# A change to a kernel

A Trainium2 kernel in raw Bass. Each change is traced through the code before it is run; then its result is given, and at the end why.

## The inputs

The reference program's inputs, by name, type and shape:

~~~text
x: float32 [3125, 128]
src: int32 [100000]
dst: int32 [100000]
edge_type_8: int32 [100000]
edge_weight1: float32 [100000, 1]
L0_gnn_W1l: float32 [128, 128]
L0_gnn_b1: float32 [128]
L0_gnn_W1r: float32 [128, 128]
L0_gnn_W2l: float32 [128, 128]
L0_gnn_b2: float32 [128]
L0_gnn_W2r: float32 [128, 128]
L1_gnn_q_w0: float32 [128, 128]
L1_gnn_q_b0: float32 [128]
L1_gnn_k_w0: float32 [128, 128]
L1_gnn_k_b0: float32 [128]
L1_gnn_v_w0: float32 [128, 128]
L1_gnn_v_b0: float32 [128]
L1_gnn_s_w0: float32 [128, 128]
L1_gnn_s_b0: float32 [128]
L1_gnn_q_w1: float32 [128, 128]
L1_gnn_q_b1: float32 [128]
L1_gnn_k_w1: float32 [128, 128]
L1_gnn_k_b1: float32 [128]
L1_gnn_v_w1: float32 [128, 128]
L1_gnn_v_b1: float32 [128]
L1_gnn_s_w1: float32 [128, 128]
L1_gnn_s_b1: float32 [128]
L2_gnn_Wq: float32 [128, 128]
L2_gnn_bq: float32 [128]
L2_gnn_Wk: float32 [128, 128]
L2_gnn_bk: float32 [128]
L2_gnn_Wv: float32 [128, 128]
L2_gnn_bv: float32 [128]
L2_gnn_Wo: float32 [128, 128]
L2_gnn_bo: float32 [128]
L2_gnn_edge_bias: float32 [8, 8]
L2_gnn_W1: float32 [128, 128]
L2_gnn_b1: float32 [128]
L2_gnn_W2: float32 [128, 128]
L2_gnn_b2: float32 [128]
L2_gnn_g1: float32 [128]
L2_gnn_be1: float32 [128]
L2_gnn_g2: float32 [128]
L2_gnn_be2: float32 [128]
L3_gnn_W1: float32 [128, 128]
L3_gnn_b1: float32 [128]
L3_gnn_W2: float32 [128, 128]
L3_gnn_b2: float32 [128]
~~~

## The kernel

This version passes the check below. Parts that the changes do not touch are left out, as marked.

~~~python
from contextlib import ExitStack
import concourse.bass as bass
from concourse import mybir
F32 = mybir.dt.float32
BF16 = mybir.dt.bfloat16
I32 = mybir.dt.int32
U8 = mybir.dt.uint8
ALU = mybir.AluOpType
ACT = mybir.ActivationFunctionType
AX = mybir.AxisListType
P = 128
N = 3125
E = 100000
D = 128
HEADS = 8
CH = D // HEADS
TYPES = 8
NB = 25
NX = N // NB
NP = P
NODES = NP * NB
# ... lines 22 to 24 left out
LOOPS = 28
# ... lines 26 to 29 left out
STEPS = GROUP * GROUPS
# ... lines 31 to 33 left out
LO = 64
HI = NODES // LO
AW = D + 2 * HEADS
PER_BANK = 4
BLOCKS = [(b, min(b + PER_BANK, NB)) for b in range(0, NB, PER_BANK)]
NBLK = len(BLOCKS)
QBUF = 4
LINEAR = 6
BIASES = 17
PIECES = 5
PIECE = NB // PIECES
NEG = -1.0e30
SCALE = CH ** -0.5
EPS = 1e-5
SUM, ATT, MAX = "sum", "att", "max"
KINDS = [SUM, SUM, ATT, ATT, ATT, MAX, MAX]
PASSES = len(KINDS)
# ... lines 51 to 57 stand in the diff
    "graph": [["T_att4"], ["wo4"], [], [], ["T_ffn4"], ["up4"], ["down4"], [], [], []],
    "gin1": [["T_z5"], ["lin5"]],
    "gin2": [["T_z6"], ["lin6"], []],
}
def in_stages(phase):
    n = len(PHASES[phase])
    for slot in range(NBLK + n - 1):
# ... lines 65 to 83 stand in the diff
                    done.append(taken[on_vector])
                    by_vector.append(on_vector)
                at += n
    return plan, done, by_vector
def gnn_kernel(nc, A):
    JOB, TAKEN, BY_VECTOR = job_plan()
    MARK = {}
    NORM = {}
    def job_end(name, b):
        first, n = JOB[name, b]
        return TAKEN[first + n - 1]
    ctx = ExitStack()
    with ctx:
# ... lines 97 to 126 left out
        H = sb("H", [P, NB, D])
        KEEP = sb("KEEP", [P, NB * D])
# ... lines 129 to 133 left out
        W = sb("W", [P, 20, D])
        brow3 = sb("brow3", [3, LINEAR, D], BF16)
        affine = sb("affine", [P, 4, D])
        ebias = sb("ebias", [P, TYPES, HEADS])
        ident = sb("ident", [P, P])
        upper = sb("upper", [HI, HI])
        ones_bf = sb("ones_bf", [3, P], BF16)
# ... lines 141 to 158 left out
        before = sb("before", [P, 1], I32)
# ... lines 160 to 189 left out
        T1 = outs[:, 0:NB * D].rearrange("p (i f) -> p i f", f=D)
        aT = work[:, 0:NODES]
        T2 = work[:, NB * D:2 * NB * D].rearrange("p (i f) -> p i f", f=D)
        KN = KEEP[:, :].rearrange("p (i f) -> p i f", f=D)
# ... lines 194 to 238 left out
        banks_ps = ctx.enter_context(nc.psum_tensor("banks_ps", [P, 4 * 512], F32))
        bank = [banks_ps[:, b * 512:(b + 1) * 512] for b in range(4)]
        pair_ps = ctx.enter_context(nc.psum_tensor("pair_ps", [P, 2 * 512], F32))
        hist_ps, flag_ps = pair_ps[:, 0:512], pair_ps[:, 512:1024]
        cin_ps = ctx.enter_context(nc.psum_tensor("cin_ps", [P, 512], F32))
        cout_ps = ctx.enter_context(nc.psum_tensor("cout_ps", [P, 512], F32))
# ... lines 245 to 247 left out
        LA = [ps[:, 0:HEADS * (GROUP + 1)].rearrange("p (h t) -> p h t", h=HEADS) for ps in (cin_ps, cout_ps)]
        pick_bank = [b[:, 0:3 * D].rearrange("p (a f) -> p a f", a=3)
                     for b in (bank[1], bank[2], bank[3], cin_ps, cout_ps)]
        source_bank = [bank[0][0:NP, u * P:(u + 1) * P] for u in range(RING)] + [hist_ps[0:NP, 0:P]]
        s_x = [sem(f"x_loaded{b}") for b in range(NBLK)]
# ... lines 253 to 260 left out
        s_vec = sem("vec_done")
        s_pe = sem("pe_jobs")
        s_act = sem("act_jobs")
        s_evict = sem("projections_taken")
# ... lines 265 to 307 left out
        s_node = [sem(f"node_rows_landed{b}") for b in range(NBLK)]
# ... lines 309 to 350 left out
        W_ORDER = ["L0_gnn_W1l", "L0_gnn_W1r", "L0_gnn_W2l", "L0_gnn_W2r",
                   "L1_gnn_k_w0", "L1_gnn_v_w0", "L1_gnn_q_w0", "L1_gnn_s_w0",
                   "L1_gnn_k_w1", "L1_gnn_v_w1", "L1_gnn_q_w1", "L1_gnn_s_w1",
                   "L2_gnn_Wk", "L2_gnn_Wv", "L2_gnn_Wq", "L2_gnn_Wo", "L2_gnn_W1", "L2_gnn_W2",
                   "L3_gnn_W1", "L3_gnn_W2"]
        B_ORDER = ["L0_gnn_b1", "L0_gnn_b2", "L2_gnn_bo", "L2_gnn_b2", "L3_gnn_b1", "L3_gnn_b2",
# ... lines 357 to 361 left out
        wi = {n: i for i, n in enumerate(W_ORDER)}
        bi = {n: i for i, n in enumerate(B_ORDER)}
# ... lines 364 to 369 left out
        def table_count(k):
            return 16 * NBLK * sum(KINDS[j] != ATT for j in range(k + 1))
        def kvq_stores(b):
            return 3 + 2 * (b == 0) + (b == NBLK - 1)
        def kvq_count(k, b):
            mine = range(b % QBUF, NBLK, QBUF)
            return 16 * (att_number(k) * sum(kvq_stores(i) for i in mine) + sum(kvq_stores(i) for i in mine if i <= b))
        def node_count(k, b):
            return 16 * (BLOCKS[b][1] - BLOCKS[b][0]) * (k + 1)
# ... lines 379 to 382 left out
        def _(v):
            done = [0]
            def step(ins, mark=None):
                done[0] += 1
                ins.then_inc(s_vec, 1)
                v.wait_ge(s_vec, done[0])
                if mark:
                    MARK[mark] = done[0]
# ... lines 391 to 393 left out
            def tiles(a, b):
                return a[0:NP, BLOCKS[b][0]:BLOCKS[b][1], :]
            def spread(a, b, last=D):
                b0, b1 = BLOCKS[b]
                return a[0:NP, b0:b1].unsqueeze(2).to_broadcast([NP, b1 - b0, last])
            roots = {}
            def moments(name, src, b):
                b0, b1 = BLOCKS[b]
                for i in range(b0, b1):
                    ins = v.bn_stats(bn_st[0:NP, i, :], src[0:NP, i, :])
                step(ins)
                for i in range(b0, b1):
                    ins = v.bn_aggr(mean_var[0:NP, i, :], bn_st[0:NP, i, :])
                step(ins)
                step(v.tensor_scalar(var[0:NP, b0:b1], mean_var[0:NP, b0:b1, 1], EPS, None, ALU.add),
                     f"var_{name}_{b}")
                roots[name, b] = len(roots) + 1
            def rectified(src, dst, b):
                for i in range(*BLOCKS[b]):
                    ins = v.tensor_scalar(dst[0:NP, i, :], src[0:NP, i, :], mean_var[0:NP, i, 0:1], 0.0,
                                          ALU.subtract, ALU.max)
                step(ins)
            def inverse_root(name, b):
                b0, b1 = BLOCKS[b]
                v.wait_ge(s_root, roots[name, b])
                step(v.reciprocal(rinv[0:NP, b0:b1], root[0:NP, b0:b1]), f"rinv_{name}_{b}")
            def mapped(name, src, dst, b, row, more, mark=None):
                for i in range(*BLOCKS[b]):
                    ins = v.scalar_tensor_tensor(src[0:NP, i, :], src[0:NP, i, :], mean_var[0:NP, i, 0:1],
# ... lines 423 to 425 left out
                for i in range(*BLOCKS[b]):
                    ins = v.scalar_tensor_tensor(dst[0:NP, i, :], src[0:NP, i, :], rinv[0:NP, i:i + 1], more(i),
# ... lines 428 to 430 left out
            def rank_edges():
                def counted(ins, n):
                    ins.then_inc(s_rank, 1)
# ... lines 434 to 499 left out
            step(v.tensor_scalar(unsorted_i[:, :], flag_ps[:, 301:302], 0.0, None, ALU.is_gt), "order")
# ... lines 501 to 503 left out
            step(v.tensor_copy(dstf, dst_i[:, :]), "ordered")
# ... lines 505 to 509 left out
            step(v.tensor_scalar(fence[:, :], same[:, :], -1.0, -NEG, ALU.add, ALU.mult))
# ... lines 511 to 514 left out
            step(v.tensor_copy(tails[:, 1, :], small[:, 1:2].to_broadcast([P, P])))
            step(v.tensor_copy(tails[:, 0, :], small[:, 3:4].to_broadcast([P, P])), "whole")
            step(v.tensor_tensor(typef, dstf, dstf[:, 0:1].to_broadcast([P, STEPS]), ALU.is_equal))
            step(v.tensor_reduce(small[:, 7:8], typef, AX.X, ALU.add))
            step(v.tensor_copy(small[:, 8:9], part_i[:, :]))
            step(v.tensor_copy(tile_base[:, :], first_i[:, :]))
            step(v.tensor_tensor(head_i[:, :], small[:, 7:8], small[:, 8:9], ALU.add), "heads")
# ... lines 522 to 527 left out
            step(v.tensor_tensor(ahead, by_window, by_window[:, :, 0:1].to_broadcast([P, STEPS // SPAN, SPAN]),
# ... lines 529 to 533 left out
            def plain_group(k, it, s):
# ... lines 535 to 542 left out
                ops = (ALU.mult, ALU.add) if KINDS[k] == SUM else (ALU.add, ALU.max)
                for j in range(GROUP):
# ... lines 545 to 549 left out
                    for i, (u, step_of) in enumerate(picked):
# ... lines 551 to 560 left out
            def one_hot(k, it, s, piece):
                t0, t1 = piece * PIECE, (piece + 1) * PIECE
                for i, (u, _) in enumerate(units(k, s)):
                    if piece == 0:
                        v.wait_ge(s_tile, pick_number(k, it, s) + (i + 1))
                    ins = v.tensor_tensor(hot_src[k][u][:, t0:t1, :],
                                          pick_tile[u].unsqueeze(1).to_broadcast([NP, PIECE, P]),
                                          tile_no[:, t0:t1, :], ALU.is_equal)
                    if piece == PIECES - 1:
                        ins.then_inc(s_onehot, 1)
            def whole_rows(k, it, s):
                for i, (u, j) in enumerate(units(k, s)):
                    v.wait_ge(s_pick, pick_number(k, it, s) + (i + 1))
                    v.tensor_reduce(ring_plain[:, s, j, :], pick_bank[u].rearrange("p a f -> p f a"), AX.X,
                                    ALU.add).then_inc(s_whole, 1)
            def take_apart(k):
                if k in (0, 5):
                    v.wait_ge(s_norm, NBLK if k == 0 else 4 * NBLK)
                else:
                    v.wait_ge(s_act, job_end("lin0" if k == 1 else "lin5", NBLK - 1))
                h3 = H[0:NP, :, :]
                step(v.tensor_copy(tile_no, lo_iota[0:NP, 1:NB + 1].unsqueeze(2).to_broadcast([NP, NB, P])))
# ... lines 583 to 588 left out
            def hots(it, s, part):
# ... lines 590 to 594 left out
                v.tensor_tensor(hot[:, b, :, :],
                                lohi[:, part, bass.ds(first, GROUP)].unsqueeze(2).to_broadcast([P, GROUP, width]),
                                lo_iota[:, 0:width].unsqueeze(1).to_broadcast([P, GROUP, width]),
                                ALU.is_equal).then_inc(s_hot, 1)
            def edge_bias(it, s, part):
# ... lines 600 to 602 left out
                if part == 0:
                    v.tensor_tensor(hot_ty[:, :, :],
                                    typef[:, bass.ds(first, GROUP)].unsqueeze(2).to_broadcast([P, GROUP, TYPES]),
                                    lo_iota[:, 0:TYPES].unsqueeze(1).to_broadcast([P, GROUP, TYPES]),
                                    ALU.is_equal).then_inc(s_bias, 1)
                elif part == 1:
                    v.tensor_tensor(bias_k,
                                    hot_ty.unsqueeze(2).to_broadcast([P, GROUP, HEADS, TYPES]),
                                    ebias[:, :, :].rearrange("p k h -> p h k").unsqueeze(1).to_broadcast(
                                        [P, GROUP, HEADS, TYPES]), ALU.mult).then_inc(s_bias, 1)
                else:
                    v.tensor_reduce(bias[:, bass.ds(first, GROUP), :], bias_k, AX.X, ALU.add).then_inc(s_bias, 1)
            def part_a(k, it, s, g):
                b = s % 2
                n = 0
                def chain(ins):
                    nonlocal n
                    n += 1
                    ins.then_inc(s_att, 1)
# ... lines 622 to 626 left out
                chain(v.copy_predicated(prod, near_late[:, s, :].unsqueeze(2).to_broadcast(wide),
                                        next_q.unsqueeze(1).to_broadcast(wide)))
# ... lines 629 to 631 left out
                chain(v.tensor_reduce(scores, prod.rearrange("p j (h c) -> p j h c", c=CH), AX.X, ALU.add))
                if k == 4:
                    chain(v.tensor_tensor(scores, scores, bias[:, bass.ds(first, GROUP), :], ALU.add))
                v.wait_ge(s_idx, g * 4 + (idx_base[k] + 4))
                chain(v.tensor_tensor_scan(flat(MS[:, s, :, :]), flat(fences[:, s, :, :]),
                                           flat(UA[:, s, 1, :, :]), 0.0, ALU.add, ALU.max))
                chain(v.tensor_tensor(UA[:, s, 0, :, 1:GROUP + 1], MS[:, s, :, 0:GROUP],
                                      fences[:, s, :, 1:GROUP + 1], ALU.add))
                chain(v.tensor_tensor(DE[:, b, :, :, :], UA[:, s, :, :, 1:GROUP + 1],
                                      MS[:, s, :, 1:GROUP + 1].unsqueeze(1).to_broadcast([P, 2, HEADS, GROUP]),
# ... lines 642 to 645 left out
            def part_b(k, it, s, g):
                b = s % 2
                n = 0
                def chain(ins):
                    nonlocal n
                    n += 1
                    ins.then_inc(s_att, 1)
# ... lines 653 to 655 left out
                chain(v.tensor_tensor_scan(flat(LS[:, s, :, :]), flat(LD[:, b, :, :]), flat(LA[b][:, :, :]),
                                           0.0, ALU.mult, ALU.add))
                vals = ring[:, s, :, D:2 * D].rearrange("p j (h c) -> p j h c", c=CH)
                wts = LA[b][:, :, 1:GROUP + 1].rearrange("p h j -> p j h").unsqueeze(3).to_broadcast(
# ... lines 660 to 664 left out
                chain(v.tensor_tensor_scan(OS[b], dB[b], msg[b], 0.0, ALU.mult, ALU.add))
                assert n == B_STEPS
            def carry_scan(k):
                v.wait_ge(s_cin, cin_count(k))
                turned = cin_ps[:, 0:3 * P].rearrange("p (a q) -> p a q", a=3)
                if KINDS[k] == SUM:
                    step(v.tensor_tensor_scan(carT[:, 0, :], whole[:, :], turned[:, 0, :], 0.0, ALU.mult, ALU.add))
                elif KINDS[k] == MAX:
                    step(v.tensor_tensor_scan(carT[:, 0, :], fenceT[:, :], turned[:, 0, :], NEG, ALU.add, ALU.max))
                else:
                    m = carT[:, 1, :]
                    step(v.tensor_tensor_scan(m, fenceT[:, :], turned[:, 1, :], 0.0, ALU.add, ALU.max))
                    step(v.tensor_copy(carE[:, 0, 0:1], fenceT[:, 0:1]))
                    step(v.tensor_tensor(carE[:, 0, 1:P], m[:, 0:P - 1], fenceT[:, 1:P], ALU.add))
# ... lines 679 to 681 left out
                    for i in (0, 2):
                        step(v.tensor_tensor(carT[:, i, :], turned[:, i, :], carE[:, 1, :], ALU.mult))
                        step(v.tensor_tensor_scan(carT[:, i, :], carE[:, 0, :], carT[:, i, :], 0.0,
                                                  ALU.mult, ALU.add))
                for i in (0, 1, 2) if KINDS[k] == ATT else (0,):
                    by_max = KINDS[k] == MAX or i == 1
                    step(v.memset(tails[:, i, 0:1], NEG if by_max else 0.0))
                    step(v.tensor_tensor(tails[:, i, 1:P], carT[:, i, 0:P - 1], (contF if by_max else contT)[:, 1:P],
                                         ALU.add if by_max else ALU.mult), f"carry{k}")
            def join_heads(k):
                v.wait_ge(s_cout, k + 1)
                if KINDS[k] != ATT:
                    v.wait_ge(s_head, 16 * (k + 1))
                    step(v.tensor_tensor(head[:, 0:D], head[:, 0:D], cout_ps[:, 0:D],
                                         ALU.add if KINDS[k] == SUM else ALU.max), f"head{k}")
# ... lines 697 to 709 left out
                more = tails[:, 0, :].rearrange("p (h c) -> p h c", c=CH)
                step(v.tensor_tensor(vals, vals, new.unsqueeze(2).to_broadcast(wide), ALU.mult))
                step(v.tensor_tensor(more, before_o, old.unsqueeze(2).to_broadcast(wide), ALU.mult))
                step(v.tensor_tensor(vals, vals, more, ALU.add))
                step(v.tensor_tensor(dn, dn, new, ALU.mult))
                step(v.tensor_tensor(old, old, before_l[:, :, 0], ALU.mult))
                step(v.tensor_tensor(dn, dn, old, ALU.add))
                step(v.tensor_copy(mx, head_w[:, 0, :]), f"head{k}")
            def finish_setup():
# ... lines 719 to 727 left out
                step(v.tensor_scalar(contF[:, :], contT[:, :], -1.0, -NEG, ALU.add, ALU.mult))
                step(v.tensor_scalar(fenceT[:, :], whole[:, :], -1.0, -NEG, ALU.add, ALU.mult))
# ... lines 730 to 733 left out
                step(v.memset(ones_bf[:, :], 1.0))
            def prepare_weights():
                v.wait_ge(s_weights, 16 * N_WEIGHTS)
                for name in ("L1_gnn_q_w0", "L1_gnn_q_w1", "L2_gnn_Wq"):
                    step(v.tensor_scalar(W[:, wi[name], :], W[:, wi[name], :], SCALE, None, ALU.mult))
                for name in ("L1_gnn_q_b0", "L1_gnn_q_b1", "L2_gnn_bq"):
                    step(v.tensor_scalar(brow[:, bi[name], :], brow[:, bi[name], :], SCALE, None, ALU.mult))
                parts = brow3[0:1, :, :], brow_low[:, 0, :, :], brow_low[:, 1, :, :]
                rest = brow[:, 0:LINEAR, :]
                for i, part in enumerate(parts):
# ... lines 744 to 747 left out
            def run_pass(k):
                if KINDS[k] != ATT:
# ... lines 750 to 753 left out
                    more = [(LOOPS // 2, finish_setup), (LOOPS * 3 // 4, prepare_weights)] if k == 0 else []
                    begin = 1
                    for end, prepare in more + [(LOOPS - 1, None)]:
# ... lines 757 to 765 left out
                else:
# ... lines 767 to 774 left out
                    for i, a in ((1, MS), (2, LS)):
                        step(v.tensor_copy(tails[:, i, :].rearrange("p (h c) -> p h c", c=CH),
                                           a[:, RING - 1, :, GROUP].unsqueeze(2).to_broadcast([P, HEADS, CH])),
# ... lines 778 to 784 left out
            def degrees():
# ... lines 786 to 788 left out
                step(v.tensor_tensor_scan(end_sb[:, :], hist_tmp[:, :], deg_sb[:, :], 0.0, ALU.mult, ALU.add),
# ... lines 790 to 792 left out
                step(v.tensor_scalar(end_sb[:, :], end_sb[:, :], small[0:HI, 4:5], None, ALU.add), "info")
            deg, end, has, per_degree, tmp_n = (info[0:NP, i, :] for i in range(5))
            def node_tables():
                v.wait_ge(s_infold, 32)
                step(v.tensor_scalar(end, end, -1.0, 0.0, ALU.add, ALU.max))
                step(v.tensor_copy(last_i[0:NP, :], end), "last")
# ... lines 799 to 802 left out
            def joined(k, b, name):
                v.wait_ge(s_node[b], node_count(k, b))
                rows3 = tiles(node_rows(k), b)
                weight = per_degree if KINDS[k] == SUM else has
                step(v.tensor_tensor(rows3, rows3, spread(weight, b), ALU.mult),
                     f"{name}_{b}" if KINDS[k] == SUM else None)
                if KINDS[k] == MAX:
                    step(v.tensor_tensor(rows3, rows3, tiles(H, b), ALU.add), f"{name}_{b}")
            def attended(k, b, mark=None):
                b0, b1 = BLOCKS[b]
                v.wait_ge(s_node[b], node_count(k, b))
                rows3 = tiles(node_rows(k), b)
                r3 = rden[0:NP, b0:b1, :]
                dens = rows3[:, :, D + HEADS:AW]
                if k == 4:
                    step(v.tensor_scalar(dens, dens, 1e-16, None, ALU.add))
                step(v.reciprocal(r3, dens))
                step(v.tensor_tensor(r3, r3, spread(has, b, HEADS), ALU.mult))
                vals = rows3[:, :, 0:D].rearrange("p i (h c) -> p i h c", c=CH)
                step(v.tensor_tensor(vals, vals, r3.unsqueeze(3).to_broadcast([NP, b1 - b0, HEADS, CH]), ALU.mult),
                     mark)
            def projected(k, name, b, n_w):
                b0, b1 = BLOCKS[b]
# ... lines 826 to 828 left out
                if used:
                    v.wait_ge(s_kvq[b % QBUF], used)
                for i in range(b0, b1):
                    j = JOB[name, b][0] + i - b0
                    ps = bank[j % 4][0:NP, :]
                    v.wait_ge(s_pe, j + 1)
                    if n_w == 4:
                        v.tensor_tensor(KN[0:NP, i, :], ps[:, 3 * D:4 * D], bias_row[0:NP, 3 * D:4 * D], ALU.add)
# ... lines 837 to 842 stand in the diff
            degrees()
# ... lines 844 to 859 stand in the diff
                    v.wait_ge(s_act, job_end("lin1", b))
                    plus(tiles(XR, b), tiles(T2, b), b)
                    moments("in2", XR, b)
                    rectified(XR, H, b)
                elif stage == 3:
                    inverse_root("in2", b)
            def clear_carries(k, name):
                v.wait_ge(s_evict, job_end(name, NBLK - 1))
# ... lines 868 to 873 left out
            for stage, b in out_last("conv1"):
                if stage == 0:
                    attended(2, b)
                    plus(tiles(node_rows(2), b)[:, :, 0:D], tiles(KN, b), b, f"in3_{b}")
# ... lines 878 to 883 left out
            for stage, b in out_last("conv2"):
                if stage == 3:
                    projected(4, "qkv4", b, 3)
                elif stage == 0:
                    attended(3, b)
                    plus(tiles(XR, b), tiles(KN, b), b)
                    plus(tiles(XR, b), tiles(node_rows(3), b)[:, :, 0:D], b)
                    moments("in4", XR, b)
                    rectified(XR, H, b)
                elif stage == 1:
                    inverse_root("in4", b)
            xr3 = XR[0:NP, :, :]
            step(v.tensor_tensor(xr3, xr3, affine[0:NP, 3, :].unsqueeze(1).to_broadcast([NP, NB, D]), ALU.add))
            clear_carries(4, "qkv4")
            run_pass(4)
            carry_scan(4)
            join_heads(4)
            for stage, b in in_stages("graph"):
# ... lines 902 to 913 stand in the diff
                    moments("h5", XR, b)
                    rectified(XR, H, b)
                elif stage == 9:
                    inverse_root("h5", b)
            run_pass(5)
            carry_scan(5)
            join_heads(5)
            for stage, b in in_stages("gin1"):
# ... lines 922 to 926 left out
            for stage, b in in_stages("gin2"):
                if stage == 0:
                    joined(6, b, "z6")
                elif stage == 2:
                    v.wait_ge(s_act, job_end("lin6", b))
                    plus(tiles(XR, b), tiles(T2, b), b, f"result_{b}")
        @block.scalar
        def _(act):
            scaled = [0]
            def turned(name, b, dst, func=ACT.Copy, **more):
                b0, b1 = BLOCKS[b]
                j = JOB[name, b][0]
                act.wait_ge(s_pe, j + 1)
                act.activation(dst[:, b0 * NP:b1 * NP], bank[j % 4][:, 0:(b1 - b0) * NP], func, **more)\
                    .then_inc(s_act, 1)
            def laid(name, b, dst, func=ACT.Copy):
                b0, b1 = BLOCKS[b]
                j = JOB[name, b][0]
                act.wait_ge(s_pe, j + 1)
# ... lines 946 to 951 stand in the diff
                act.activation(root[0:NP, b0:b1], var[0:NP, b0:b1], ACT.Sqrt).then_inc(s_root, 1)
            def scale_rows(name, b):
                act.wait_ge(s_vec, MARK[f"rinv_{name}_{b}"])
                for i in range(*BLOCKS[b]):
                    ins = act.activation(H[0:NP, i, :], H[0:NP, i, :], ACT.Copy, scale=rinv[0:NP, i:i + 1])
                ins.then_inc(s_norm, 1)
                scaled[0] += 1
                NORM[name, b] = scaled[0]
            def stage_group(k, it, s, far=False):
                first = it * (RING * GROUP) + s * GROUP
                act.copy(near_idx[:, s, 0, :], src_i[:, bass.ds(first, GROUP)]).then_inc(s_idx, 1)
                if KINDS[k] == ATT:
# ... lines 964 to 966 left out
                    act.copy(fences[:, s, :, 1:GROUP + 1],
                             fence[:, bass.ds(first, GROUP)].unsqueeze(1).to_broadcast([P, HEADS, GROUP]))\
                        .then_inc(s_idx, 1)
            def number_tiles(k, it, s):
                n = pick_number(k, it, s)
                for u, j in units(k, s):
                    at = it * (RING * GROUP) + (s * GROUP + j)
                    act.copy(pick_src[u], src_i[:, bass.ds(at, 1)].to_broadcast([P, NP])).then_inc(s_col, 1)
                for i, (u, _) in enumerate(units(k, s)):
                    act.wait_ge(s_across, n + (i + 1))
                    act.activation(pick_tile[u], source_bank[u], ACT.Relu, bias=tile_base[0:NP, 0:1])\
                        .then_inc(s_tile, 1)
            def weigh(k, s, g):
# ... lines 980 to 983 left out
                act.activation(dB[b].rearrange("p (h c t) -> p h c t", h=HEADS, c=CH)[:, :, :, 1:GROUP + 1],
                               DE[:, b, 0, :, :].unsqueeze(2).to_broadcast([P, HEADS, CH, GROUP]), ACT.Exp)\
# ... lines 986 to 999 left out
            def lay_queries(k, it, s, g, far):
# ... lines 1001 to 1006 left out
                else:
# ... lines 1008 to 1010 left out
                    act.copy(prod, window[:, at, 0:D].unsqueeze(1).to_broadcast([P, GROUP, D])).then_inc(s_laid, 1)
            def att_pass(k, far):
# ... lines 1013 to 1015 left out
                act.wait_ge(s_vec, MARK[f"cleared{k}"])
# ... lines 1017 to 1054 left out
            def carry_exps(k):
                act.wait_ge(s_vec, MARK[f"carry_in{k}"])
                act.activation(carE[:, :, :], carE[:, :, :], ACT.Exp).then_inc(s_cexp, 1)
                act.wait_ge(s_vec, MARK[f"head_in{k}"])
                act.activation(head_w[:, 1:3, :], head_w[:, 1:3, :], ACT.Exp).then_inc(s_hexp, 1)
            for stage, b in in_stages("start"):
                if stage == 0:
                    take_root("h0", b)
                elif stage == 1:
                    scale_rows("h0", b)
                else:
# ... lines 1066 to 1084 stand in the diff
                    scale_rows("in2", b)
                elif stage == 4:
                    turned("T_in2", b, aT)
            act.wait_ge(s_vec, MARK["windows"])
            slow = act.value_load(slow_i[0:1, 0:1], min_val=0, max_val=1)
            run_pass(2)
            carry_exps(2)
            for stage, b in in_stages("conv1"):
                if stage == 0:
                    turned("T_in3", b, aT, ACT.Relu)
            run_pass(3)
            carry_exps(3)
            for stage, b in in_stages("conv2"):
                if stage == 0:
                    take_root("in4", b)
                elif stage == 1:
                    scale_rows("in4", b)
                elif stage == 2:
                    turned("T_in4", b, aT)
            run_pass(4)
            carry_exps(4)
# ... lines 1106 to 1121 stand in the diff
                    take_root("h5", b)
                elif stage == 9:
                    scale_rows("h5", b)
            run_pass(5)
            for stage, b in in_stages("gin1"):
                if stage == 0:
                    turned("T_z5", b, aT)
                else:
                    laid("lin5", b, H, ACT.Relu)
            run_pass(6)
            for stage, b in in_stages("gin2"):
                if stage == 0:
                    turned("T_z6", b, aT)
                elif stage == 1:
                    laid("lin6", b, T2)
        @block.tensor
        def _(pe):
            def open_bank(j):
                if j >= 4:
                    pe.wait_ge(s_evict if BY_VECTOR[j - 4] else s_act, TAKEN[j - 4])
                return bank[j % 4]
            def turn(name, b, src):
                b0, b1 = BLOCKS[b]
                ps = open_bank(JOB[name, b][0])
# ... lines 1146 to 1162 stand in the diff
                pe.wait_ge(s_act, job_end(xt_name, b))
                for i in range(b0, b1):
                    ps = open_bank(JOB[name, b][0] + i - b0)
                    pe.matmul(ps[0:NP, 0:n_w * D], aT[:, i * NP:(i + 1) * NP], W[:, w_at:w_at + n_w, :],
                              start=True, stop=True).then_inc(s_pe, 1)
            def carry_turns(k):
                n = 3 if KINDS[k] == ATT else 1
                if KINDS[k] == ATT:
                    pe.wait_ge(s_vec, MARK[f"tails{k}"])
                else:
                    pe.wait_ge(s_agg, agg_base[k] + STEPS)
                for i in range(n):
                    src = tails[:, i, :] if KINDS[k] == ATT else out_plain[:, RING - 1, GROUP - 1, :]
                    ins = pe.transpose(cin_ps[:, i * P:(i + 1) * P], src, ident[:, :])
                ins.then_inc(s_cin, 1)
                pe.wait_ge(s_vec, MARK[f"carry{k}"])
                for i in range(n):
                    ins = pe.transpose(cout_ps[:, i * P:(i + 1) * P], tails[:, i, :], ident[:, :])
                ins.then_inc(s_cout, 1)
            def across(k, it, s):
                for i, (u, _) in enumerate(units(k, s)):
                    pe.wait_ge(s_col, pick_number(k, it, s) + (i + 1))
                    pe.nop(nofuse=True)
                    pe.matmul(source_bank[u], pick_src[u], ident[:, :], start=True, stop=True)\
                        .then_inc(s_across, 1)
            def pick(k, it, s):
                for i, (u, _) in enumerate(units(k, s)):
# ... lines 1190 to 1192 left out
                    for t in range(NB):
                        ins = pe.matmul(pick_bank[u], hot_src[k][u][:, t, :], parts3[:, :, t, :],
                                        start=(t == 0), stop=(t == NB - 1))
                    ins.then_inc(s_pick, 1)
            def count_degrees(k, it, s):
                if k == 0:
                    pe.wait_ge(s_hot, (it * RING + (s + 1)) * 2)
                    for j in range(GROUP):
                        ins = pe.matmul(hist_ps[0:HI, 0:LO], hot_hi[:, s % 2, j, :], hot_lo[:, s % 2, j, :],
                                        start=False, stop=False, skip_group_check=True)
# ... lines 1203 to 1209 stand in the diff
                for s in range(3):
                    count_degrees(k, 0, s)
                pick(k, 1, 0)
                across(k, 1, 2)
                count_degrees(k, 0, 3)
                across(k, 1, 3)
                for it in range(1, last):
                    for s in range(RING):
                        count_degrees(k, it, s)
# ... lines 1219 to 1223 left out
                for s in range(RING):
                    count_degrees(k, last, s)
                    if s + 1 < RING:
                        pick(k, last, s + 1)
            pe.wait_ge(s_const, 7)
            for stage, b in in_stages("start"):
                if stage == 2:
                    pe.wait_ge(s_norm, NORM["h0", b])
                    turn("T_h0", b, H)
            pe.wait_ge(s_vec, MARK["disorder"])
            pe.matmul(flag_ps[:, 301:302], carT[:, 1, :], small[:, 9:10], start=True, stop=True).then_inc(s_order, 1)
            pe.wait_ge(s_vec, MARK["whole"])
            pe.matmul(flag_ps[:, P:2 * P], tails[:, 1, :], ident[:, :], start=True, stop=True)
            pe.matmul(flag_ps[:, 0:P], tails[:, 0, :], ident[:, :], start=True, stop=True).then_inc(s_flagT, 1)
            pe.wait_ge(s_vec, MARK["far"])
            pe.matmul(flag_ps[:, 300:301], carT[:, 1, :], small[:, 5:6], start=True, stop=True).then_inc(s_far, 1)
            pe.matmul(hist_ps[0:HI, 0:LO], zero_bf[:, 0:HI], zero_bf[:, :], start=True, stop=False,
                      skip_group_check=True).then_inc(s_hist, 1)
            pick_rows(0)
            pe.matmul(hist_ps[0:HI, 0:LO], zero_bf[:, 0:HI], zero_bf[:, :], start=False, stop=True,
                      skip_group_check=True).then_inc(s_hist, 1)
            pe.wait_ge(s_vec, MARK["row_totals"])
            pe.matmul(flag_ps[0:HI, 256:257], upper[:, :], end_sb[:, LO - 1:LO], start=True, stop=True)\
                .then_inc(s_off, 1)
# ... lines 1248 to 1270 stand in the diff
                elif stage == 5:
                    project("qkvs2", b, wi["L1_gnn_k_w0"], 4, "T_in2")
            carry_turns(2)
            for stage, b in in_stages("conv1"):
                if stage == 0:
                    pe.wait_ge(s_vec, MARK[f"in3_{b}"])
                    turn("T_in3", b, node_rows(2))
                else:
                    project("qkvs3", b, wi["L1_gnn_k_w1"], 4, "T_in3")
            carry_turns(3)
            for stage, b in in_stages("conv2"):
                if stage == 2:
                    pe.wait_ge(s_norm, NORM["in4", b])
                    turn("T_in4", b, H)
                elif stage == 3:
                    project("qkv4", b, wi["L2_gnn_Wk"], 3, "T_in4")
            carry_turns(4)
            for stage, b in in_stages("graph"):
                if stage == 0:
# ... lines 1290 to 1296 stand in the diff
                elif stage == 5:
                    b0, b1 = BLOCKS[b]
                    ps = open_bank(JOB["up4", b][0])
                    pe.wait_ge(s_act, job_end("T_ffn4", b))
# ... lines 1301 to 1307 stand in the diff
                if stage == 0:
# ... lines 1309 to 1315 stand in the diff
                if stage == 0:
# ... lines 1317 to 1323 stand in the diff
                return a.rearrange("(p i) f -> p i f", i=NB)
            def block_of(a, b):
                return by_part(a)[:, BLOCKS[b][0]:BLOCKS[b][1], :]
            sp.dma_start(XR[NX:NP, :, :], by_part(A["x"])[0:NP - NX, :, :]).then_inc(s_spare, 16)
            for b, (b0, b1) in enumerate(BLOCKS):
                for p0, p1 in ((0, EVEN), (EVEN, NX)):
                    sp.dma_start(XR[p0:p1, b0:b1, :], block_of(A["x"], b)[p0:p1, :, :]).then_inc(s_x[b], 16)
            sp.wait_ge(s_vec, MARK["pads"])
            for dst, name in ((src_i, "src"), (dst_i, "dst"), (type_i, "edge_type_8")):
                by_row = A[name][0:FULL * STEPS].rearrange("(p t) -> p t", t=STEPS)
                for p0, p1 in ((0, EVEN), (EVEN, FULL)):
                    sp.dma_start(dst[p0:p1, :], by_row[p0:p1, :]).then_inc(s_edges, 16)
                sp.dma_start(dst[FULL:FULL + 1, 0:REST], A[name][FULL * STEPS:E].rearrange("(p t) -> p t", p=1))\
                    .then_inc(s_edges, 16)
            row_ends = A["dst"][0:FULL * STEPS].rearrange("(p t) -> p t", t=STEPS)[:, STEPS - 1:STEPS]
# ... lines 1339 to 1341 left out
            for b, (b0, b1) in enumerate(BLOCKS):
                sp.wait_ge(s_norm, NORM["h0", b])
                sp.dma_start(block_of(table[0], b), H[0:NP, b0:b1, :]).then_inc(s_table, 16)
            for i, n in enumerate(W_ORDER):
                sp.dma_start(W[:, i, :], A[n]).then_inc(s_weights, 16)
            for i, n in enumerate(B_ORDER):
                sp.dma_start(brow[:, i, :], A[n].unsqueeze(0)).then_inc(s_weights, 16)
            for i, n in enumerate(AFFINE):
# ... lines 1350 to 1353 left out
            sp.dma_start(colb[:, :], A["L2_gnn_b1"].unsqueeze(1), allow_slow_non_contiguous=True)\
                .then_inc(s_weights, 16)
            def store_rows(k):
                w = AW if KINDS[k] == ATT else D
                dst = rows[KINDS[k]].rearrange("(p t) f -> p (t f)", t=STEPS)
                for it in range(LOOPS):
                    for s in range(RING):
# ... lines 1361 to 1365 left out
                        sp.dma_start(dst[:, g * (GROUP * w):(g + 1) * (GROUP * w)],
                                     slot_out(k, s).rearrange("p j f -> p (j f)")).then_inc(s_store[s], 16)
            def spread_biases(k):
                first, n = bi[FIRST_BIAS[k]], 3 + (k != 4)
                sp.dma_start(bias_row[:, 0:n * D], bias_rows[first * D:(first + n) * D].partition_broadcast(P))\
                    .then_inc(s_brow, 16)
            def store_kvq(k, name):
                at, after = by_part(qtable[k][:, 0:D]), by_part(qtable[k][:, D:2 * D])
                for b, (b0, b1) in enumerate(BLOCKS):
                    rows3 = kvq[:, b % QBUF, 0:b1 - b0, :]
                    queries = rows3[:, :, 2 * D:3 * D]
                    done = s_kvq[b % QBUF]
                    sp.wait_ge(s_evict, job_end(name, b))
                    sp.dma_start(block_of(table[k], b), rows3[:, :, 0:2 * D]).then_inc(done, 16)
# ... lines 1380 to 1386 left out
                    if b == NBLK - 1:
                        sp.dma_start(after[NP - 1:NP, NB - 1, :], queries[NP - 1:NP, b1 - b0 - 1, :])\
                            .then_inc(done, 16)
            def store_linear(k, name):
                for b, (b0, b1) in enumerate(BLOCKS):
                    sp.wait_ge(s_act, job_end(name, b))
                    sp.dma_start(block_of(table[k], b), H[0:NP, b0:b1, :]).then_inc(s_table, 16)
            store_rows(0)
            sp.wait_ge(s_vec, MARK["biases"])
            for i in range(2):
                sp.dma_start(brow3[1 + i:2 + i, :, :], brow_low[:, i, :, :]).then_inc(s_parts, 16)
            sp.dma_start(bias_rows.rearrange("(o n) -> o n", o=1),
                         brow[:, :, :].rearrange("p i f -> p (i f)")).then_inc(s_brows, 16)
            sp.wait_ge(s_vec, MARK["info"])
            for i, a in enumerate((deg_sb, end_sb)):
# ... lines 1402 to 1406 left out
            store_linear(1, "lin0")
# ... lines 1408 to 1418 left out
            for b, (b0, b1) in enumerate(BLOCKS):
                sp.wait_ge(s_norm, NORM["h5", b])
                sp.dma_start(block_of(table[5], b), H[0:NP, b0:b1, :]).then_inc(s_table, 16)
            store_rows(5)
            store_linear(6, "lin5")
            store_rows(6)
            for b, (b0, b1) in enumerate(BLOCKS):
                sp.wait_ge(s_vec, MARK[f"result_{b}"])
                for p0, p1 in ((0, EVEN), (EVEN, NX)):
                    sp.dma_start(block_of(A["out"], b)[p0:p1, :, :], XR[p0:p1, b0:b1, :]).then_inc(s_out, 16)
            sp.wait_ge(s_out, 32 * NBLK)
        @block.gpsimd
        def _(pool):
# ... lines 1432 to 1436 left out
            pool.memset(ident[:, :], 0.0).then_inc(s_zero, 1)
            pool.memset(upper[:, :], 1.0).then_inc(s_zero, 1)
            pool.wait_ge(s_zero, 2)
            pool.affine_select(out=ident[:, :], in_=ident[:, :], compare_op=ALU.not_equal, fill=1.0, base=0,
# ... lines 1441 to 1443 left out
            def fetch(dst, tab, idx, done):
                pool.indirect_dma_start(dst, None, tab, bass.IndirectOffsetOnAxis(ap=idx, axis=0))\
# ... lines 1446 to 1464 left out
            def run_pass(k):
                if KINDS[k] == ATT:
                    for b in range(NBLK - QBUF, NBLK):
# ... lines 1468 to 1493 left out
            def fetch_nodes(k):
                w = AW if KINDS[k] == ATT else D
                if k == 0:
                    pool.wait_ge(s_vec, MARK["heads"])
# ... lines 1498 to 1500 left out
                pool.wait_ge(s_vec, MARK[f"head{k}"])
# ... lines 1502 to 1504 left out
                if k == 0:
                    pool.wait_ge(s_vec, MARK["last"])
                for b, (b0, b1) in enumerate(BLOCKS):
# ... lines 1508 to 1529 left out
            pool.wait_ge(s_vec, MARK["order"])
# ... lines 1531 to 1535 left out
            pool.wait_ge(s_vec, MARK["windows"])
# ... lines 1537 to 1558 left out
~~~

## The check

Each version is built for the chip and then run in the instruction-level simulator with its race detector on. The run must end, and the outputs must be finite and agree with the reference within bounds. A version can fail by a data race, a semaphore race, a deadlock, NaN or inf, wrong values, a read of memory that it has not written, or a refusal by the build. The simulator fills memory that was never written with NaN and refuses most reads of bytes that still belong to an earlier tile.

## Change 1, to the kernel above

~~~diff
--- before.py
+++ after.py
@@ -51,7 +51,9 @@
 PICKS = {0: [1, 1, 1, 1], 1: [1, 1, 1, 1], 5: [2, 1, 1, 1], 6: [2, 1, 1, 1]}
 PHASES = {
     "start": [[], [], ["T_h0"]],
+    "right0": [["xw0"]],
     "sage1": [["T_agg0"], ["lin0"], ["T_h1"]],
+    "right1": [["xw1"]],
     "sage2": [["T_agg1"], ["lin1"], [], [], ["T_in2"], ["qkvs2"]],
     "conv1": [["T_in3"], ["qkvs3"]],
     "conv2": [[], [], ["T_in4"], ["qkv4"]],
@@ -65,19 +67,22 @@
         for stage in reversed(range(n)):
             if 0 <= slot - stage < NBLK:
                 yield stage, slot - stage
+def ordered(phase, *order):
+    for slot in range(NBLK + len(PHASES[phase]) - 1):
+        for stage in order:
+            if 0 <= slot - stage < NBLK:
+                yield stage, slot - stage
 def out_last(phase):
     last = len(PHASES[phase]) - 1
-    for slot in range(NBLK + last):
-        for stage in (*reversed(range(last)), last):
-            if 0 <= slot - stage < NBLK:
-                yield stage, slot - stage
+    return ordered(phase, *reversed(range(last)), last)
 def job_plan():
     plan, at, done, by_vector, taken = {}, 0, [], [], {False: 0, True: 0}
     for phase, stages in PHASES.items():
         for stage, b in in_stages(phase):
             for name in stages[stage]:
-                on_vector = name.startswith("qkv")
-                n = BLOCKS[b][1] - BLOCKS[b][0] if on_vector else 1
+                by_tile = name.startswith("qkv")
+                on_vector = by_tile or name in ("wo4", "down4")
+                n = BLOCKS[b][1] - BLOCKS[b][0] if by_tile else 1
                 plan[name, b] = (at, n)
                 for _ in range(n):
                     taken[on_vector] += 1
@@ -837,6 +842,20 @@
                     v.tensor_tensor(kvq[:, b % QBUF, i - b0, :], ps[:, 0:3 * D], bias_row[0:NP, 0:3 * D],
                                     ALU.add).then_inc(s_evict, 1)
                 v.wait_ge(s_evict, job_end(name, b))
+            def joined_terms(name, right, dst, b):
+                b0, b1 = BLOCKS[b]
+                j = JOB[name, b][0]
+                v.wait_ge(s_act, job_end(right, b))
+                v.wait_ge(s_pe, j + 1)
+                ps = bank[j % 4][0:NP, 0:(b1 - b0) * D].rearrange("p (i f) -> p i f", f=D)
+                step(v.tensor_tensor(tiles(dst, b), ps, tiles(KN, b), ALU.add), f"{name}_{b}")
+            def with_residual(name, dst, residual, b):
+                b0, b1 = BLOCKS[b]
+                j = JOB[name, b][0]
+                v.wait_ge(s_pe, j + 1)
+                ps = bank[j % 4][0:NP, 0:(b1 - b0) * D].rearrange("p (i f) -> p i f", f=D)
+                v.tensor_tensor(tiles(dst, b), ps, tiles(residual, b), ALU.add).then_inc(s_evict, 1)
+                v.wait_ge(s_evict, TAKEN[j])
             def plus(dst, a, b, mark=None):
                 step(v.tensor_tensor(dst, dst, a, ALU.add), mark)
             run_pass(0)
@@ -844,16 +863,20 @@
             carry_scan(0)
             join_heads(0)
             node_tables()
-            for stage, b in in_stages("sage1"):
+            for stage, b in ordered("sage1", 0, 1):
                 if stage == 0:
                     joined(0, b, "agg0")
+                else:
+                    joined_terms("lin0", "xw0", H, b)
             v.wait_ge(s_brows, 16)
             run_pass(1)
             carry_scan(1)
             join_heads(1)
-            for stage, b in out_last("sage2"):
+            for stage, b in ordered("sage2", 4, 3, 2, 0, 5, 1):
                 if stage == 0:
                     joined(1, b, "agg1")
+                elif stage == 1:
+                    joined_terms("lin1", "xw1", T2, b)
                 elif stage == 5:
                     projected(2, "qkvs2", b, 4)
                 elif stage == 2:
@@ -902,12 +925,12 @@
                 if stage == 0:
                     attended(4, b, f"att4_{b}")
                 elif stage == 2:
-                    v.wait_ge(s_act, job_end("wo4", b))
+                    with_residual("wo4", T1, H, b)
                     moments("ffn4", T1, b)
                 elif stage == 3:
                     mapped("ffn4", T1, T2, b, 0, lambda i: affine[0:NP, 1, :], f"ffn4_{b}")
                 elif stage == 7:
-                    v.wait_ge(s_act, job_end("down4", b))
+                    with_residual("down4", T1, T2, b)
                     moments("out4", T1, b)
                 elif stage == 8:
                     mapped("out4", T1, XR, b, 2, lambda i: XR[0:NP, i, :])
@@ -946,6 +969,10 @@
                 act.activation(dst[0:NP, b0:b1, :],
                                bank[j % 4][0:NP, 0:(b1 - b0) * D].rearrange("p (i f) -> p i f", f=D), func)\
                     .then_inc(s_act, 1)
+            def rectified_sum(name, b, dst):
+                act.wait_ge(s_vec, MARK[f"{name}_{b}"])
+                rows3 = dst[0:NP, BLOCKS[b][0]:BLOCKS[b][1], :]
+                act.activation(rows3, rows3, ACT.Relu).then_inc(s_act, 1)
             def take_root(name, b):
                 b0, b1 = BLOCKS[b]
                 act.wait_ge(s_vec, MARK[f"var_{name}_{b}"])
@@ -1066,19 +1093,23 @@
                     turned("T_h0", b, KEEP)
             act.wait_ge(s_vec, MARK["ordered"])
             run_pass(0)
+            for _, b in in_stages("right0"):
+                laid("xw0", b, KN)
             for stage, b in in_stages("sage1"):
                 if stage == 0:
                     turned("T_agg0", b, aT)
                 elif stage == 1:
-                    laid("lin0", b, H, ACT.Relu)
+                    rectified_sum("lin0", b, H)
                 else:
                     turned("T_h1", b, KEEP)
             run_pass(1)
+            for _, b in in_stages("right1"):
+                laid("xw1", b, KN)
             for stage, b in in_stages("sage2"):
                 if stage == 0:
                     turned("T_agg1", b, aT)
                 elif stage == 1:
-                    laid("lin1", b, T2, ACT.Relu)
+                    rectified_sum("lin1", b, T2)
                 elif stage == 2:
                     take_root("in2", b)
                 elif stage == 3:
@@ -1106,16 +1137,12 @@
             for stage, b in in_stages("graph"):
                 if stage == 0:
                     turned("T_att4", b, aT)
-                elif stage == 1:
-                    laid("wo4", b, T1)
                 elif stage == 2:
                     take_root("ffn4", b)
                 elif stage == 4:
                     turned("T_ffn4", b, KEEP)
                 elif stage == 5:
                     turned("up4", b, aT, ACT.Gelu, bias=colb[:, 0:1])
-                elif stage == 6:
-                    laid("down4", b, T1)
                 elif stage == 7:
                     take_root("out4", b)
                 elif stage == 8:
@@ -1146,17 +1173,16 @@
                 for i in range(b0, b1):
                     ins = pe.transpose(ps[:, (i - b0) * NP:(i - b0 + 1) * NP], src[0:NP, i, 0:D], ident[0:NP, 0:NP])
                 ins.then_inc(s_pe, 1)
-            def linear(name, b, terms, b_at, xt_name, more=None):
+            def linear(name, b, xt, w_at, xt_name, b_at=None):
                 b0, b1 = BLOCKS[b]
-                ps = open_bank(JOB[name, b][0])
+                ps = open_bank(JOB[name, b][0])[0:NP, 0:(b1 - b0) * D]
+                if b_at is not None:
+                    pe.matmul(ps.rearrange("p (i f) -> p i f", f=D), ones_bf[:, 0:NP],
+                              brow3[:, b_at, :].unsqueeze(1).to_broadcast([3, b1 - b0, D]), start=True, stop=False)
                 pe.wait_ge(s_act, job_end(xt_name, b))
                 for i in range(b0, b1):
-                    acc = ps[0:NP, (i - b0) * D:(i - b0 + 1) * D]
-                    for m, (xt, w_at) in enumerate(terms):
-                        pe.matmul(acc, xt[:, i * NP:(i + 1) * NP], W[:, w_at, :], start=(m == 0), stop=False)
-                    if more is not None:
-                        pe.matmul(acc, ident[0:NP, 0:NP], more[0:NP, i, :], start=False, stop=False)
-                    ins = pe.matmul(acc, ones_bf[:, 0:NP], brow3[:, b_at, :], start=False, stop=True)
+                    ins = pe.matmul(ps[:, (i - b0) * D:(i - b0 + 1) * D], xt[:, i * NP:(i + 1) * NP], W[:, w_at, :],
+                                    start=b_at is None, stop=b_at is None or i == b1 - 1)
                 ins.then_inc(s_pe, 1)
             def project(name, b, w_at, n_w, xt_name):
                 b0, b1 = BLOCKS[b]
@@ -1203,7 +1229,10 @@
                     ins.then_inc(s_hist, 1)
             def pick_rows(k):
                 last = LOOPS - 1
-                pe.wait_ge(s_act, job_end({0: "T_h0", 1: "T_h1", 5: "down4", 6: "lin5"}[k], NBLK - 1))
+                if k == 5:
+                    pe.wait_ge(s_evict, job_end("down4", NBLK - 1))
+                else:
+                    pe.wait_ge(s_act, job_end({0: "T_h0", 1: "T_h1", 6: "lin5"}[k], NBLK - 1))
                 pe.wait_ge(s_vec, MARK[f"parts{k}"])
                 across(k, 1, 0)
                 across(k, 1, 1)
@@ -1248,23 +1277,27 @@
             carry_turns(0)
             pe.wait_ge(s_vec, MARK["biases"])
             pe.wait_ge(s_parts, 32)
+            for _, b in in_stages("right0"):
+                linear("xw0", b, KEEP, wi["L0_gnn_W1r"], "T_h0", bi["L0_gnn_b1"])
             for stage, b in in_stages("sage1"):
                 if stage == 0:
                     pe.wait_ge(s_vec, MARK[f"agg0_{b}"])
                     turn("T_agg0", b, node_rows(0))
                 elif stage == 1:
-                    linear("lin0", b, [(aT, wi["L0_gnn_W1l"]), (KEEP, wi["L0_gnn_W1r"])], bi["L0_gnn_b1"], "T_agg0")
+                    linear("lin0", b, aT, wi["L0_gnn_W1l"], "T_agg0")
                 else:
                     pe.wait_ge(s_act, job_end("lin0", b))
                     turn("T_h1", b, H)
             pick_rows(1)
             carry_turns(1)
+            for _, b in in_stages("right1"):
+                linear("xw1", b, KEEP, wi["L0_gnn_W2r"], "T_h1", bi["L0_gnn_b2"])
             for stage, b in in_stages("sage2"):
                 if stage == 0:
                     pe.wait_ge(s_vec, MARK[f"agg1_{b}"])
                     turn("T_agg1", b, node_rows(1))
                 elif stage == 1:
-                    linear("lin1", b, [(aT, wi["L0_gnn_W2l"]), (KEEP, wi["L0_gnn_W2r"])], bi["L0_gnn_b2"], "T_agg1")
+                    linear("lin1", b, aT, wi["L0_gnn_W2l"], "T_agg1")
                 elif stage == 4:
                     pe.wait_ge(s_norm, NORM["in2", b])
                     turn("T_in2", b, H)
@@ -1290,7 +1323,7 @@
                     pe.wait_ge(s_vec, MARK[f"att4_{b}"])
                     turn("T_att4", b, node_rows(4))
                 elif stage == 1:
-                    linear("wo4", b, [(aT, wi["L2_gnn_Wo"])], bi["L2_gnn_bo"], "T_att4", H)
+                    linear("wo4", b, aT, wi["L2_gnn_Wo"], "T_att4", bi["L2_gnn_bo"])
                 elif stage == 4:
                     pe.wait_ge(s_vec, MARK[f"ffn4_{b}"])
                     turn("T_ffn4", b, T2)
@@ -1301,7 +1334,7 @@
                     pe.matmul(ps[:, 0:(b1 - b0) * NP], W[:, wi["L2_gnn_W1"], :], KEEP[:, b0 * NP:b1 * NP],
                               start=True, stop=True).then_inc(s_pe, 1)
                 elif stage == 6:
-                    linear("down4", b, [(aT, wi["L2_gnn_W2"])], bi["L2_gnn_b2"], "up4", T2)
+                    linear("down4", b, aT, wi["L2_gnn_W2"], "up4", bi["L2_gnn_b2"])
             pick_rows(5)
             carry_turns(5)
             for stage, b in in_stages("gin1"):
@@ -1309,7 +1342,7 @@
                     pe.wait_ge(s_vec, MARK[f"z5_{b}"])
                     turn("T_z5", b, node_rows(5))
                 else:
-                    linear("lin5", b, [(aT, wi["L3_gnn_W1"])], bi["L3_gnn_b1"], "T_z5")
+                    linear("lin5", b, aT, wi["L3_gnn_W1"], "T_z5", bi["L3_gnn_b1"])
             pick_rows(6)
             carry_turns(6)
             for stage, b in in_stages("gin2"):
@@ -1317,7 +1350,7 @@
                     pe.wait_ge(s_vec, MARK[f"z6_{b}"])
                     turn("T_z6", b, node_rows(6))
                 elif stage == 1:
-                    linear("lin6", b, [(aT, wi["L3_gnn_W2"])], bi["L3_gnn_b2"], "T_z6")
+                    linear("lin6", b, aT, wi["L3_gnn_W2"], "T_z6", bi["L3_gnn_b2"])
         @block.sync
         def _(sp):
             def by_part(a):
~~~

### Trace

**Step 1. The hunks in order.**
- PHASES gains `right0` with `xw0` and `right1` with `xw1`: 7 jobs each, so later job numbers and banks `j % 4` move.
- `ordered` is added and `out_last` becomes a call of it. `job_plan` moves `wo4` and `down4` to the vector count, `s_evict`.
- Vector gains `joined_terms` (bank + KN into H or T2, `s_vec`) and `with_residual` (bank + H or T2 into T1, `s_evict`).
- The vector loops of sage1, sage2 and graph call them.
- Scalar gains `rectified_sum` (in-place Relu, `s_act`) and `laid` of xw0 and xw1 into KN. It loses `laid` of wo4 and down4.
- `linear` writes one bias matmul over the block first, then one matmul per tile.
- `pick_rows(5)` waits on `s_evict` instead of `s_act`.
- The remaining `linear` calls get the new arguments.

**Step 2. Counting.** `BLOCKS` has 7 entries: six of 4 tiles and one of 1. Start uses jobs 0–6 (T_h0), right0 uses 7–13, and sage1 begins at 14. `TAKEN` for xw0 is 8..14 on `s_act`; scalar runs `for _, b in in_stages("right0")` between pass 0 and sage1, so its increments arrive in that order. In sage1 every job is still counted on `s_act`: T_agg0 and T_h1 by `turned`, lin0 by the single `.then_inc(s_act, 1)` in `rectified_sum`. Scalar's loop is the plan's own `in_stages`, so no number slips. wo4 and down4 each get one `s_evict` increment from `with_residual`. In the plan's slot s, down4(s-6) precedes wo4(s-1). Vector at slot s+1 runs stage 7, down4(s-6), before stage 2, wo4(s-1). The order agrees, and `TAKEN[j]` is valid because n = 1.

**Step 3. Does the new PSUM grouping keep the bias?** For block 0, `ps` is 512 fp32 columns, one 2 KiB bank. The bias matmul has out `[128, 4, 128]`, lhsT `ones_bf[:, 0:NP]` (3 partitions) and a broadcast `[3, 4, 128]` rhs, both BF16, with `start=True`. The Trainium skill's PSUM page says the first matmul of a group clears the bits of the bank and sets those it writes, and later matmuls without the flag add where bits are set. The four tile matmuls have `start=False`, so all add; `stop` falls on tile 3. For block 6 there is one tile, with start false and stop true. Without a bias (lin0, lin1) each tile has `start=True` and clears the whole bank's bits, but not its data. No column receives a second matmul, so the earlier tiles stay intact. The values are right. How the group check treats a wide start followed by narrow members is not printed.

**Step 4. KN is KEEP: does `laid("xw0", b, KN)` destroy an operand?** `KN = KEEP[:, :].rearrange(...)`. Block 0 writes columns 0–511, exactly the columns its matmuls read as `xt[:, i * NP:(i + 1) * NP]`, i = 0..3. Scalar waits `s_pe >= j + 1`, set by the last matmul of the block. The TensorE page states that matmuls start and complete in program order, so all reads are over. Block 1 reads columns 512–1023, untouched. Later, `turned("T_h1", b, KEEP)` overwrites block b of KN. Scalar has already passed `act.wait_ge(s_vec, MARK[f"{name}_{b}"])`, which vector sets after reading KN. In sage2 `projected(2, ..)` writes KN block b at slot b+5; `joined_terms` read it at slot b+1 and waited through `step`. This place is safe.

**Step 5. Early writes to banks.** xw1's bias matmul runs right after `carry_turns(1)`, without a wait on agg1. Could vector still read `pick_bank` (banks 1–3), or scalar still read bank 0? `carry_turns(1)` waits `s_agg >= agg_base[1] + STEPS` and `MARK["carry1"]`. Vector reaches carry1 after its pass, hence after `whole_rows`. Scalar's bank-0 reads feed `s_tile`, which `one_hot` awaits. The carry mark therefore covers both. `brow3` is guarded by `pe.wait_ge(s_parts, 32)`, placed before right0.

**Step 6. `joined_terms` and its destinations.** The lin0 sum goes to H on vector, scalar rectifies it, and T_h1 and `store_linear(1, "lin0")` wait on `s_act` for lin0, so they see rectified rows; `take_apart(1)` waits the same count. lin1 goes to T2; stage 2 waits `job_end("lin1", b)` before `plus`. One PSUM operand and one SBUF operand on vector is legal. `MARK["lin0_b"]` is set in vector's function, which precedes scalar's.

**Step 7. Can sage2 lock up with order 4, 3, 2, 0, 5, 1?** Take slot 5. PE: qkvs2(0) jobs J..J+3, T_in2(1) = J+4, lin1(4) = J+5, T_agg1(5) = J+6. T_in2(1) needs J evicted, which is vector's stage 5 of this slot. Before that vector runs inverse_root in2(2), needing scalar slot 4, and stage 2 for block 3, needing lin1(3), also scalar slot 4. Joined(5) has no engine behind it that waits on this slot. Then `projected` evicts J..J+3, PE runs T_in2(1) and lin1(4), whose T_agg1(4) scalar took at the end of slot 4, and vector's last stage joins block 4. At slot 1, lin1(0) needs T_agg1(0) from slot 0. At the last slot, 11, only qkvs2(6) remains. No cycle forms.

**Step 8. Can graph lock up?** The eviction of down4 moved from scalar stage 6 to vector stage 7, one slot later. Slot 6 is the full one: down4(0) = J, up4(1), T_ffn4(2), wo4(5), T_att4(6) = J+4. T_att4(6) needs down4(0) taken, which is vector slot 7 stage 7. Does vector need T_att4(6) first? Slot 7 has no h5 block at stages 8 and 9 (7 - 8 < 0), so stage 7 comes at once. Slot 6 stage 3 needs the ffn4(3) root, scalar slot 5 stage 2, and stage 2 needs wo4(4), PE slot 5. T_ffn4(2) needs the bank of wo4(4), evicted by that same stage 2. The order is satisfiable. Slot 8: down4(2) needs down4(1), vector slot 8 stage 7; before it stage 8 needs out4(0)'s root, scalar slot 7 stage 7. Slot 9: down4(3) needs wo4(6), vector slot 8 stage 2; up4(4) needs down4(2), vector slot 9 stage 7. It runs through to the end. Part of `mapped` is left out, so its root wait is assumed to be the one `inverse_root` shows.

**Step 9. Residuals.** wo4 formerly added H through the identity, and down4 added T2; `with_residual` receives the same H and T2. H was normalised by scalar under `s_norm`, PE waited for it before T_in4, and vector followed through qkv4's `s_pe`. T2 is vector's own. T1's earlier pass-4 content is drained before `s_node`, on which `attended` waits. `with_residual` then waits on its own `s_evict` before `moments`.

**Step 10. `pick_rows(5)`.** `s_evict` at down4(6) follows up4(6) and every earlier scalar eviction, since down4(6) itself waits `job_end("up4", 6)`. Banks 0–3 are free. wo4 and down4 appear in no other printed `s_act` wait.

**Step 11. Weighing.** No fault is found. The riskiest new access is the in-place write of xw0 and xw1 over the transposed rows in KEEP, closed by `act.wait_ge(s_pe, j + 1)` in `laid`. The remaining doubts are the group check on the split accumulation and the unseen lines. The forecast is that the version passes.

Verdict before the run: it passes the check (chance of passing: 83 in 100).

### Result

The version passed the check. It also gave the right result on a Trainium2 chip.

## Why change 1 passed

A near version deadlocked:

~~~text
DeadlockException: Deadlock detected!
simulate(): machine quiescent with 26 timeline(s) still parked — deadlock:
  core 0 I-24651: parked on SemWait { wait: SyncWait { sync_type: semaphore, id: 116, ant_name: Some("pe_jobs"), wait_mode: sem_ge_imm, wait_value: Some(57), wait_reg: None }, receive_overhead_ns: 8 }
  core 0 I-41014: parked on SemWait { wait: SyncWait { sync_type: semaphore, id: 118, ant_name: Some("projections_taken"), wait_mode: sem_ge_imm, wait_value: Some(1), wait_reg: None }, receive_overhead_ns: 29 }
[cut]
~~~

From that version to this one:

~~~diff
--- before.py
+++ after.py
@@ -873,5 +873,5 @@
             carry_scan(1)
             join_heads(1)
-            for stage, b in ordered("sage2", 4, 3, 2, 0, 1, 5):
+            for stage, b in ordered("sage2", 4, 3, 2, 0, 5, 1):
                 if stage == 0:
                     joined(1, b, "agg1")
~~~

The place most easily broken is vector's order in `sage2`. Its jobs start at 42. Slot 5 gives PE `qkvs2`(0) as 52–55, `T_in2`(1) as 56, `lin1`(4) as 57 and `T_agg1`(5) as 58. PE issues in that order, and before job 56 `open_bank` waits on `s_evict` for job 52, whose `TAKEN` is 1.

In the near version, stage 1 preceded stage 5. `joined_terms` for `lin1`(4) waited `s_pe` >= 58, while the evictions of 52–55 stood behind it in `projected`. PE could not pass job 56, so neither moved.

The message agrees: `projections_taken` at 1 is likely PE's wait before `T_in2`(1), and `pe_jobs` at 57 is likely scalar's `turned("T_in2", b, aT)` for block 1. Vector's own wait is not among the printed lines.

`ordered("sage2", 4, 3, 2, 0, 5, 1)` evicts 52–55 first, so 56 and 57 run and stage 1 gets its 58. The deciding rule comes from the code: each vector wait must be reachable with only the evictions vector has already issued, since a job opens its bank on job j − 4. The simulator run and the chip run both passed.

The trace in hindsight. The forecast was right. Step 7 decided it: its J is 52, so J+4 is 56 and J+5 is 57, and it found vector evicting J to J+3 before the last stage joins block 4. It did not spell out that stage 1 ahead of stage 5 would lock, which the near run shows. Step 8's graph slots recount correctly. Step 5 rests on left-out lines of the pass bodies, step 8 on `mapped`'s left-out wait, and step 9 on left-out lines of the node fetch. The pass settles step 3's doubt: the simulator accepted one wide bias matmul followed by narrower accumulating ones.

To carry over. When a PSUM bank's eviction moves to another engine or a loop's stage order changes, number the jobs of one full slot and check that no wait on a later job precedes the evictions which free the banks for it.
